# A change to a kernel

A Trainium2 kernel in Tile for eight cores. Each change is traced through the code before it is run; then its result is given, and at the end why.

## The inputs

From the reference program:

~~~python
kernel_name = 'mk_prb_d1_jaxref_r4_a3a1dd'
~~~

The reference program's inputs, by name, type and shape, before any split over the cores:

~~~text
L0_attn_x: bfloat16 [2, 2048, 256]
L0_attn_Wqk_t: bfloat16 [256, 256]
L0_attn_Wv_t: bfloat16 [256, 256]
L0_attn_Wo_t: bfloat16 [256, 256]
L0_attn_tau_t: bfloat16 [16, 1, 1]
L0_attn_Wqk_c: bfloat16 [256, 256]
L0_attn_Wv_c: bfloat16 [256, 256]
L0_attn_Wo_c: bfloat16 [256, 256]
L0_attn_tau_c: bfloat16 [8, 1, 1]
L0_attn_ln1_w: bfloat16 [256]
L0_attn_ln1_b: bfloat16 [256]
L0_attn_ln2_w: bfloat16 [256]
L0_attn_ln2_b: bfloat16 [256]
L0_attn_gamma1: bfloat16 [256]
L0_attn_gamma2: bfloat16 [256]
L0_ffn_router_W: bfloat16 [256, 8]
L0_ffn_router_b: bfloat16 [8]
L0_ffn_W1: bfloat16 [8, 256, 1024]
L0_ffn_b1: bfloat16 [8, 1024]
L0_ffn_W2: bfloat16 [8, 1024, 256]
L0_ffn_b2: bfloat16 [8, 256]
~~~

## The kernel

This version passes the check below. Parts that the changes do not touch are left out, as marked.

~~~python
import concourse.bass as bass
import concourse.tile as tile
from concourse import mybir
from concourse.libnrt import logical_to_physical_core_id
from concourse.masks import make_identity
from concourse.kernels.custom_comms.operand import get_peer_info
dt = mybir.dt
BF, F32 = dt.bfloat16, dt.float32
A = mybir.AluOpType
AF = mybir.ActivationFunctionType
AX = mybir.AxisListType
EPS = 1e-5
ALL = [list(range(8))]
def input_shard_spec():
    head4 = ("core_b", "hbm")
    return {
        "L0_attn_Wqk_t": (None, head4),
        "L0_attn_Wv_t": (None, head4),
        "L0_attn_tau_t": (head4, None, None),
    }
def kernel(tc, ins, outs):
    nc = tc.nc
    V, S, G, PE, SY = nc.vector, nc.scalar, nc.gpsimd, nc.tensor, nc.sync
# ... lines 24 to 27 left out
    with es:
        cst = es.enter_context(tc.sbuf_pool(name="cst", bufs=1))
        wk = es.enter_context(tc.sbuf_pool(name="wk", bufs=2))
        ep = es.enter_context(tc.sbuf_pool(name="ep", bufs=7))
        wpl = es.enter_context(tc.sbuf_pool(name="wpl", bufs=6))
        dr = es.enter_context(tc.tile_pool(name="dram", bufs=1, space=bass.MemoryType.DRAM))
        sp_ = es.enter_context(tc.psum_pool(name="sps", bufs=3))
        op_ = es.enter_context(tc.psum_pool(name="ops", bufs=1))
        mp_ = es.enter_context(tc.psum_pool(name="mps", bufs=1))
        def ct(shape, dtype, name):
            return cst.tile(shape, dtype, name=name)
        wide = [True]
        def misc():
            if wide[0]:
                return sp_.tile([128, 1024], F32, name="sm", tag="s")[:, 0:512]
            return mp_.tile([128, 512], F32, name="misc", tag="misc")[:]
        def miscb():
            if wide[0]:
                return sp_.tile([128, 2048], BF, name="smb", tag="s")[:, 0:1024]
            return mp_.tile([128, 1024], BF, name="miscb", tag="misc")[:]
        es.enter_context(tc.manual_schedule(engines={mybir.EngineType.PE, mybir.EngineType.Activation}))
        S.preload_act_table_set("natural_log_exp_and_others")
        idf = ct([128, 128], F32, "idf")
        make_identity(nc, idf[:])
        idb = ct([128, 128], BF, "idb")
        V.tensor_copy(idb[:], idf[:])
        epst = ct([128, 1], F32, "epst")
        G.memset(epst[:], EPS)
        warm = ct([128, 512], BF, "warm")
        V.memset(warm[:], 0.0)
        pid = SY.partition_id()
        bsel = pid // 4
        wq = ct([128, 2, 64], BF, "wq")
        S.dma_start(out=wq[:], in_=ins["L0_attn_Wqk_t"].rearrange("(k p) c -> p k c", p=128))
        wv = ct([128, 2, 64], BF, "wv")
        S.dma_start(out=wv[:], in_=ins["L0_attn_Wv_t"].rearrange("(k p) c -> p k c", p=128))
        vec8 = ct([8, 128], BF, "vec8")
        for i, n in enumerate(("ln1_w", "ln1_b", "ln2_w", "ln2_b")):
            S.dma_start(out=vec8[2 * i:2 * i + 2], in_=ins["L0_attn_" + n].rearrange("(k p) -> k p", p=128))
        tau4 = ct([128, 4], BF, "tau4")
        S.dma_start(out=tau4[:], in_=ins["L0_attn_tau_t"].rearrange("h a b -> (a b) h").broadcast_to([128, 4]))
        xt = [ct([128, 4, 256], BF, f"xt{P}") for P in range(4)]
        xv = x.rearrange("b (q c2 P t) d -> b P c2 t q d", q=4, c2=2, P=4, t=64)
        for P in range(4):
            for c2 in range(2):
                SY.dma_start(out=xt[P][64 * c2:64 * c2 + 64], in_=xv[bass.ds(bsel, 1), P, c2][0])
        xo = ct([128, 4, 256], BF, "xo")
        xv2 = x.rearrange("b (c P t) d -> b c t P d", c=8, P=4, t=64)
        for b in range(2):
            SY.dma_start(out=xo[64 * b:64 * b + 64], in_=xv2[b, bass.ds(pid, 1)][0])
        rw = ct([128, 2, 8], BF, "rw")
        SY.dma_start(out=rw[:], in_=ins["L0_ffn_router_W"].rearrange("(k p) c -> p k c", p=128))
        rb = ct([128, 8], BF, "rb")
        SY.dma_start(out=rb[:], in_=ins["L0_ffn_router_b"].rearrange("(o c) -> o c", o=1).broadcast_to([128, 8]))
        b1r = ct([64, 128], BF, "b1r")
        SY.dma_start(out=b1r[:], in_=ins["L0_ffn_b1"].rearrange("e (f p) -> (e f) p", p=128))
        b2 = ct([8, 256], BF, "b2")
        SY.dma_start(out=b2[:], in_=ins["L0_ffn_b2"][:, :])
        wqc = ct([128, 2, 256], BF, "wqc")
        SY.dma_start(out=wqc[:], in_=ins["L0_attn_Wqk_c"].rearrange("(k p) c -> p k c", p=128))
        wvc = ct([128, 2, 256], BF, "wvc")
        SY.dma_start(out=wvc[:], in_=ins["L0_attn_Wv_c"].rearrange("(k p) c -> p k c", p=128))
        woc = ct([128, 2, 256], BF, "woc")
        SY.dma_start(out=woc[:], in_=ins["L0_attn_Wo_c"].rearrange("(k p) c -> p k c", p=128))
        gam1 = ct([128, 256], BF, "gam1")
        SY.dma_start(out=gam1[:], in_=ins["L0_attn_gamma1"].rearrange("(o c) -> o c", o=1).broadcast_to([128, 256]))
        gam2 = ct([128, 256], BF, "gam2")
        SY.dma_start(out=gam2[:], in_=ins["L0_attn_gamma2"].rearrange("(o c) -> o c", o=1).broadcast_to([128, 256]))
        tauc = ct([128, 2], BF, "tauc")
        tcv = ins["L0_attn_tau_c"].rearrange("(v k) a b -> k (a b) v", k=4)
        for k in range(4):
            SY.dma_start(out=tauc[32 * k:32 * k + 32], in_=tcv[k].broadcast_to([32, 2]), allow_slow_non_contiguous=True)
        wo = ct([128, 4, 256], BF, "wo")
        V.memset(wo[:], 0.0)
        wov = ins["L0_attn_Wo_t"].rearrange("(R h d) c -> h d R c", h=4, d=16)
        for h in range(4):
            SY.dma_start(out=wo[32 * h:32 * h + 16], in_=wov[h])
        wps = misc()
        for _ in range(24):
            PE.matmul(wps, lhsT=warm[:, 0:128], rhs=warm[:], start=True, stop=True)
        def rsq(out_ap, in_ap, bias=0.0):
            t = wk.tile([128, 4], F32, name="rsqt")
            n = in_ap.shape[1]
            S.activation(t[:, 0:n], in_ap, AF.Ln, bias=bias)
            S.activation(out_ap, t[:, 0:n], AF.Exp, scale=-0.5)
# ... lines 113 to 115 left out
        V.tensor_copy(lnv[:], pv[:, 0:8])
        def lnc(i, k):
            return lnv[:, 2 * i + k:2 * i + k + 1]
        lb1 = ct([128, 2, 128], BF, "lb1")
        lb2 = ct([128, 2, 128], BF, "lb2")
        for k in range(2):
            V.tensor_copy(lb1[:, k, :], lnc(1, k).broadcast_to([128, 128]))
            V.tensor_copy(lb2[:, k, :], lnc(3, k).broadcast_to([128, 128]))
        pb = misc()
        for k in range(2):
# ... lines 126 to 128 left out
        LT, RT, VA, LR = [], [], [], []
        for P in range(4):
# ... lines 131 to 142 left out
        wp = ct([128, 2, 128], BF, "wp")
        def build_wp():
            stau = ct([128, 4], F32, "stau")
            V.tensor_scalar(stau[:], tau4[:], 1e-18, 0.5, op0=A.max, op1=A.mult)
            S.activation(stau[:], stau[:], AF.Ln)
            S.activation(stau[:], stau[:], AF.Exp, scale=0.5)
            for k in range(2):
                V.scalar_tensor_tensor(
                    wp[:, k, 0:64].rearrange("p (h d) -> p h d", d=16),
                    wq[:, k, :].rearrange("p (h d) -> p h d", d=16), lnc(0, k),
                    stau[:].unsqueeze(2).broadcast_to([128, 4, 16]), op0=A.mult, op1=A.mult)
                V.tensor_scalar(wp[:, k, 64:128], wv[:, k, :], lnc(0, k), None, op0=A.mult)
        def prep(P):
            st = wk.tile([128, 4, 6], F32, name="st")
            mv = wk.tile([128, 4, 2], F32, name="mv")
# ... lines 158 to 160 left out
            sc = wk.tile([128, 4], F32, name="sc")
# ... lines 162 to 164 left out
            nm = wk.tile([128, 4], F32, name="nm")
            V.scalar_tensor_tensor(nm[:], mv[:, :, 0], -1.0, sc[:], op0=A.mult, op1=A.mult)
            z = wk.tile([128, 4, 256], BF, name="z")
# ... lines 168 to 175 left out
            zT = wk.tile([128, 2, 512], BF, name="zT")
# ... lines 177 to 184 left out
            L, R = Lx[P % 2], Rx[P % 2]
            V.tensor_copy(L[:, :, :, 0:16], prv[:, :, 0])
            sq = wk.tile([128, 16, 16], F32, name="sq")
            Lv = L[:].rearrange("p q h d -> p (q h) d")
            Rv = R[:].rearrange("p q h d -> p (q h) d")
            G.tensor_copy(Rv[:, :, 0:16], Lv[:, :, 0:16])
            V.tensor_tensor(sq[:], Lv[:, :, 0:16], Lv[:, :, 0:16], op=A.mult)
            q2 = wk.tile([128, 16], F32, name="q2")
            V.tensor_reduce(q2[:], sq[:], axis=AX.X, op=A.add)
            V.tensor_scalar(Lv[:, :, 16], q2[:], -0.5, None, op0=A.mult)
            r1 = wk.tile([128, 16], F32, name="r1")
            V.scalar_tensor_tensor(r1[:], q2[:], -0.5, Lv[:, :, 16], op0=A.mult, op1=A.subtract)
            V.tensor_copy(Lv[:, :, 17], r1[:])
            V.tensor_tensor(Lv[:, :, 18], r1[:], Lv[:, :, 17], op=A.subtract)
            V.tensor_copy(Rv[:, :, 19:22], Lv[:, :, 16:19])
            V.tensor_tensor(VA[P][:, :, :, 0:16], prv[:, :, 1],
                            vb[:].rearrange("p (h d) -> p h d", h=4).unsqueeze(1).broadcast_to([128, 4, 4, 16]), op=A.add)
            yield 2
            pl = miscb()
            for q in range(4):
# ... lines 205 to 208 left out
        qcb = ct([128, 256], F32, "qcb")
        vcb = ct([128, 2], F32, "vcb")
        wqc2 = ct([128, 2, 256], BF, "wqc2")
        wvc2 = ct([128, 2, 256], BF, "wvc2")
        ones = ct([128, 128], F32, "ones")
        i32 = ct([128, 32], F32, "i32")
        tcs = ct([128, 4], F32, "tcs")
        def tailw():
            for R4 in range(4):
                V.tensor_mul(wo[:, R4, :], wo[:, R4, :], gam1[:])
            pb2 = misc()
            for k in range(2):
                PE.matmul(pb2[:, 0:256], lhsT=lb2[:, k, :], rhs=wqc[:, k, :], start=(k == 0), stop=(k == 1))
            V.tensor_copy(qcb[:], pb2[:, 0:256])
            yield 1
            pb3 = misc()
            for m in range(2):
                for k in range(2):
                    PE.matmul(pb3[:, m:m + 1], lhsT=wvc[:, k, m * 128:m * 128 + 128], rhs=lb2[:, k, 0:1],
                              start=(k == 0), stop=(k == 1))
            V.tensor_copy(vcb[:], pb3[:, 0:2])
            for k in range(2):
                V.tensor_scalar(wqc2[:, k, :], wqc[:, k, :], lnc(2, k), None, op0=A.mult)
                V.tensor_scalar(wvc2[:, k, :], wvc[:, k, :], lnc(2, k), None, op0=A.mult)
                V.tensor_mul(woc[:, k, :], woc[:, k, :], gam2[:])
            yield 1
            for b in range(2):
                V.tensor_scalar(tcs[:, 2 * b:2 * b + 2], tauc[:], 2048.0 ** -0.5, None, op0=A.mult)
            V.tensor_copy(i32[0:32, :], idf[0:32, 0:32])
            for k in range(1, 4):
                V.tensor_copy(i32[32 * k:32 * k + 32, :], idf[32 * k:32 * k + 32, 32 * k:32 * k + 32])
            V.memset(ones[:], 0.0)
            for k in range(4):
                V.memset(ones[32 * k:32 * k + 32, 32 * k:32 * k + 32], 1.0)
        NB, NO, SL = 16, 7, 64
        W1, W2 = ins["L0_ffn_W1"], ins["L0_ffn_W2"]
        xn = ct([128, 4, 256], F32, "xn")
        xnb = ct([128, 4, 256], BF, "xnb")
        xnT = ct([128, 2, 512], F32, "xnT")
        base = ct([128, 4, 256], F32, "base")
        gate = ct([128, 4], F32, "gate")
        posi = ct([128, 4], dt.int32, "posi")
        b1T = ct([128, NB, 8], F32, "b1T")
        exi = ct([128, NO], dt.int32, "exi")
        XD = dr.tile([NB * SL, 256], BF, name="XD")
        YD = dr.tile([NB * SL, 256], BF, name="YD")
# ... lines 255 to 257 left out
        YDv = YD[:].rearrange("(n p) d -> n p d", p=128)
        zero_dma = SY.dma_start(out=XDv, in_=zer[:].unsqueeze(1).broadcast_to([128, NB // 2, 256])).ins
        xg = ct([128, NB // 2, 256], BF, "xg")
        xgT = ct([128, NB // 2, 2, 128], BF, "xgT")
# ... lines 262 to 265 left out
        rwf = ct([128, 2, 8], F32, "rwf")
        G.iota(i8[:], pattern=[[1, 8]], base=0, channel_multiplier=0, allow_small_or_imprecise_dtypes=True)
        G.iota(rk[:], pattern=[[-1, 8]], base=8, channel_multiplier=0, allow_small_or_imprecise_dtypes=True)
        G.memset(oneb[:], 1.0)
        G.affine_select(out=triu[:], in_=oneb[:], pattern=[[1, 128]], compare_op=A.is_gt, fill=0.0, base=0, channel_multiplier=-1)
        wtiles = {}
        def wload(n):
            w1 = wpl.tile([128, 2, 1024], BF, name="w1", tag="w1")
            w2 = wpl.tile([128, 8, 256], BF, name="w2", tag="w2")
            if n < 8:
                SY.dma_start(out=w1[:], in_=W1[n].rearrange("(k p) f -> p k f", p=128))
                SY.dma_start(out=w2[:], in_=W2[n].rearrange("(f p) c -> p f c", p=128))
            else:
                r = SY.value_load(exi[0:1, n - 8:n - 7], min_val=0, max_val=7)
                SY.dma_start(out=w1[:], in_=W1.rearrange("e (k p) f -> e p k f", p=128)[bass.ds(r, 1)][0])
                SY.dma_start(out=w2[:], in_=W2.rearrange("e (f p) c -> e p f c", p=128)[bass.ds(r, 1)][0])
            wtiles[n] = (w1, w2)
        def b3(ap):
            return ap.unsqueeze(2).broadcast_to([128, 4, 8])
        def b4(ap):
            return ap.unsqueeze(1).broadcast_to([128, 4, 8])
        gd = ct([128, 4, 8], F32, "gd")
        sel = ct([128, NO, 8], F32, "sel")
        def router():
            st = wk.tile([128, 4, 6], F32, name="st")
            mv = wk.tile([128, 4, 2], F32, name="mv")
# ... lines 292 to 393 left out
            for q in range(4):
# ... lines 395 to 398 left out
                tc.add_manual_dep(si, zero_dma.name, sync, reason="rows are cleared first")
                sc_.append(si)
            rb_ = SY.dma_start(out=xg[:], in_=XDv).ins
            for si in sc_:
                tc.add_manual_dep(rb_, si.name, sync, reason="all rows are in place")
            for k in range(NO):
                wload(8 + k)
        def router_b():
            pb1 = miscb()
            PE.transpose(pb1[:, 0:64], b1r[:], idb[0:64, 0:64])
            V.tensor_copy(b1T[:, 0:8, :].rearrange("p e f -> p (e f)"), pb1[:, 0:64])
            tb = ct([128, 8, 8], F32, "tb")
            for k in range(NO):
                V.tensor_tensor(tb[:], b1T[:, 0:8, :].rearrange("p e f -> p f e"),
                                sel[:, k:k + 1, :].broadcast_to([128, 8, 8]), op=A.mult)
                V.tensor_reduce(b1T[:, 8 + k, :], tb[:], axis=AX.X, op=A.add)
            yield 1
            pgt = misc()
            for q in range(4):
                PE.transpose(pgt[0:8, q * 128:q * 128 + 128], gd[:, q, :], idf[:])
            gT = ct([8, 512], BF, "gT")
            V.tensor_copy(gT[:], pgt[0:8, :])
            yield 1
            for q2_ in range(2):
                pbb = misc()
                for i in range(2):
                    q = 2 * q2_ + i
                    PE.matmul(pbb[:, i * 256:i * 256 + 256], lhsT=gT[:, q * 128:q * 128 + 128], rhs=b2[:], start=True, stop=True)
                V.tensor_tensor(base[:, 2 * q2_:2 * q2_ + 2, :].rearrange("p q d -> p (q d)"), pbb,
                                xo[:, 2 * q2_:2 * q2_ + 2, :].rearrange("p q d -> p (q d)"), op=A.add)
                yield 1
        def moe():
            yield -6
            for n0 in (0, 4):
                px = miscb()
                for n in range(4):
                    for k in range(2):
                        PE.transpose(px[:, (2 * n + k) * 128:(2 * n + k) * 128 + 128],
                                     xg[:, n0 + n, k * 128:k * 128 + 128], idb[:])
                V.tensor_copy(xgT[:, n0:n0 + 4].rearrange("p n k t -> p (n k t)"), px)
                yield 1
            hTs = {}
            def up(n):
                w1, w2 = wtiles[n]
                hTs[n] = wk.tile([128, 8, SL], BF, name="hT", tag="hT", bufs=8)
                ph = misc()
                for f in range(8):
                    for k in range(2):
                        PE.matmul(ph[:, f * SL:f * SL + SL], lhsT=w1[:, k, f * 128:f * 128 + 128],
                                  rhs=xgT[:, n // 2, k, (n % 2) * SL:(n % 2) * SL + SL], start=(k == 0), stop=(k == 1))
                hb = wk.tile([128, 8, SL], BF, name="hb")
                V.tensor_tensor(hb[:], ph.rearrange("p (f t) -> p f t", f=8),
                                b1T[:, n, :].unsqueeze(2).broadcast_to([128, 8, SL]), op=A.add)
                V.tensor_scalar(hTs[n][:], hb[:], 0.0, None, op0=A.max)
            def down(ps):
                py = misc()
                ys = wk.tile([128, 2, 256], BF, name="ys")
                for i, p in enumerate(ps):
                    ns = [n for n in (2 * p, 2 * p + 1) if n < 8 + NO]
                    for f in range(8):
                        for n in ns:
                            j = n % 2
                            PE.matmul(py[SL * j:SL * j + SL, 256 * i:256 * i + 256], lhsT=hTs[n][:, f, :],
                                      rhs=wtiles[n][1][:, f, :], start=(f == 0), stop=(f == 7), tile_position=(0, SL * j))
                    if i + 1 < len(ps):
                        half[0] = True
                        yield 0
                        half[0] = False
                full = 2 * ps[-1] + 1 < 8 + NO
                if full:
                    V.tensor_copy(ys[:].rearrange("p n d -> p (n d)"), py)
                    SY.dma_start(out=YDv[ps[0]:ps[0] + 2].rearrange("n p d -> p n d"), in_=ys[:])
                else:
                    V.tensor_copy(ys[:, 0, :], py[:, 0:256])
                    V.tensor_copy(ys[0:SL, 1, :], py[0:SL, 256:512])
                    SY.dma_start(out=YDv[ps[0]], in_=ys[:, 0, :])
                    SY.dma_start(out=YDv[ps[1]][0:SL], in_=ys[0:SL, 1, :])
            for n in range(8 + NO):
                if n < 4:
                    G.memset(fr[n][:], 0.0)
                up(n)
                yield 1
                if n % 4 == 0 and n > 0:
                    yield from down([n // 2 - 2, n // 2 - 1])
                    yield 1
            yield from down([6, 7])
            yield 1
            for q in range(4):
                G.indirect_dma_start(out=yg[:, q, :], out_offset=None, in_=YD[:],
                                     in_offset=bass.IndirectOffsetOnAxis(ap=posi[:, q:q + 1], axis=0))
        yg = ct([128, 4, 256], BF, "yg")
        fr = [ct([128, 8, 256], BF, f"fr{P}") for P in range(4)]
        snT = [ct([128, 16, 32], BF, f"snT{i}") for i in range(2)]
        for i in range(2):
            G.memset(snT[i][:], 0.0)
        vT = ct([128, 2, 512], BF, "vT")
        gacc = ct([128, 128], F32, "gacc")
        V.memset(gacc[:], 0.0)
        q0 = ct([128, 256], BF, "q0")
        q1 = ct([128, 256], BF, "q1")
        G.memset(q0[:], 0.0)
        G.memset(q1[:], 0.0)
        TPAIRS = []
        TS = {pr_: ct([128, 4, 4, 4, 128], BF, "TS%d%d" % pr_) for pr_ in TPAIRS}
        Scur, Ecur, Ocur = {}, {}, {}
        steps = [(P, J) for P in range(4) for J in range(16) if (J // 4, P) not in TPAIRS]
        def emit_S(k, keep_warm=0):
            P, J = steps[k]
            JP, Jq = J // 4, J % 4
            s = [sp_.tile([128, 1024], F32, name="s", tag="s") for _ in range(2)]
            for _ in range(keep_warm):
                PE.matmul(s[0][:, 0:512], lhsT=warm[:, 0:128], rhs=warm[:], start=True, stop=True)
            for h in (2, 0, 3, 1):
                PE.matmul(s[h // 2][:, (h % 2) * 512:(h % 2) * 512 + 512],
                          lhsT=LT[JP][32 * h:32 * h + 32, Jq * 128:Jq * 128 + 128],
                          rhs=RT[P][32 * h:32 * h + 32, :], start=True, stop=True, tile_position=(32 * h, 0))
            Scur[k] = s
        def emit_exp(k):
            e = [ep.tile([128, 1024], BF, name="e", tag="e") for _ in range(2)]
            for i in range(2):
                S.activation(e[i][:], Scur[k][i][:], AF.Exp)
            Ecur[k] = e
        def emit_AV(k):
            P, J = steps[k]
# ... lines 523 to 525 left out
            if first:
                Ocur[P] = op_.tile([128, 512], F32, name="O", tag="O")
            O = Ocur[P]
            src = [(Pi, b) for Pi in range(P) if (Pi, P) in TPAIRS for b in range(4)] if first else []
            for h in range(4):
                PE.matmul(O[32 * h:32 * h + 32, :], lhsT=VA[JP][:, Jq, h, :],
                          rhs=Ecur[k][h // 2][:, (h % 2) * 512:(h % 2) * 512 + 512],
                          start=first, stop=last and not src, tile_position=(0, 32 * h))
            stored[P].extend(src)
            m = len(stored[P]) if last else min(len(stored[P]), 1)
            for i in range(m):
                Pi, b = stored[P].pop(0)
                for h in range(4):
                    PE.matmul(O[32 * h:32 * h + 32, :], lhsT=VA[Pi][:, b, h, :],
                              rhs=TS[(Pi, P)][:, b, h].rearrange("p q j -> p (q j)"),
                              start=False, stop=last and i == m - 1, tile_position=(0, 32 * h))
        stored = {P: [] for P in range(4)}
        def emit_T(k, half):
            P, J = steps[k]
            JP, Jq = J // 4, J % 4
            tp = miscb()
            for h in range(2):
                for b in range(4):
                    PE.transpose(tp[:, (4 * h + b) * 128:(4 * h + b) * 128 + 128],
                                 Ecur[k][half][:, h * 512 + b * 128:h * 512 + b * 128 + 128], idb[:])
            for h in range(2):
                V.tensor_copy(TS[(P, JP)][:, :, 2 * half + h, Jq, :],
                              tp[:, 512 * h:512 * h + 512].rearrange("p (b j) -> p b j", b=4))
        def finish(P, rcs):
            oT = wk.tile([128, 16, 32], F32, name="oT")
            V.transpose(oT[:].rearrange("p n d -> p (n d)"), Ocur[P][:])
            rcp = wk.tile([128, 16], F32, name="rcp")
            V.reciprocal(rcp[:], oT[:, :, 16])
            V.tensor_tensor(snT[P % 2][:, :, 0:16], oT[:, :, 0:16], rcp[:].unsqueeze(2).broadcast_to([128, 16, 16]), op=A.mult)
            snd = ct([128, 512], BF, f"snd{P}")
            V.transpose(snd[:], snT[P % 2][:].rearrange("p n d -> p (n d)"))
            rc = ct([128, 8, 64], BF, f"rc{P}")
            with tc.collective(replica_groups=ALL, shared_outs=[rc[:]], sems=1) as cc:
                (sem,) = cc.sems
                cc.remote_dma_broadcast_einops(rc[:], snd[:], remote_sem=sem, rearrange="R p (S t) -> S p R t")
                cc.wait_inc(sem, 16, acquire=[rc[:]])
            yield -5
            px = misc()
            for r in range(4):
                for b in range(2):
                    PE.matmul(px[64 * b:64 * b + 64, 0:256], lhsT=rc[:, 4 * b + r, :], rhs=wo[:, r, :],
                              start=(r == 0), stop=(r == 3), tile_position=(0, 64 * b))
            x1 = wk.tile([128, 256], F32, name="x1")
            x1s[P] = x1
            V.tensor_tensor(x1[:], px[:, 0:256], xn[:, P, :], op=A.add)
            st = wk.tile([128, 6], F32, name="st2")
            mv = wk.tile([128, 2], F32, name="mv2")
            V.bn_stats(st[:], x1[:])
            V.bn_aggr(mv[:], st[:])
            sc = wk.tile([128, 1], F32, name="sc2")
            yield 2
            rsq(sc[:], mv[:, 1:2], epst[:])
            z2 = wk.tile([128, 256], BF, name="z2")
            V.tensor_scalar(z2[:], x1[:], mv[:, 0:1], sc[:], op0=A.subtract, op1=A.mult)
            if P < 3:
                V.tensor_tensor(base[:, P, :], base[:, P, :], x1[:], op=A.add)
            yield -1
            pt = miscb()
            for k in range(2):
                PE.transpose(pt[:, k * 128:k * 128 + 128], z2[:, k * 128:k * 128 + 128], idb[:])
            z2T = wk.tile([128, 2, 128], BF, name="z2T")
            V.tensor_copy(z2T[:].rearrange("p k t -> p (k t)"), pt[:, 0:256])
            yield 1
            pq = misc()
            for k in range(2):
                PE.matmul(pq[:, 0:256], lhsT=z2T[:, k, :], rhs=wqc2[:, k, :], start=(k == 0), stop=(k == 1))
            qf = wk.tile([128, 256], BF, name="qf")
            V.tensor_tensor(qf[:], pq[:, 0:256], qcb[:], op=A.add)
            V.tensor_copy(q0[0:64, :], qf[0:64, :])
            V.tensor_copy(q1[64:128, :], qf[64:128, :])
            yield 1
            pg = misc()
            for b, qb in enumerate((q0, q1)):
                for m in range(2):
                    for k in range(4):
                        c0 = m * 128 + 32 * k
                        o0 = b * 64 + m * 32
                        PE.matmul(pg[32 * k:32 * k + 32, o0:o0 + 32], lhsT=qb[:, c0:c0 + 32], rhs=qf[:, c0:c0 + 32],
                                  start=True, stop=True, tile_position=(0, 32 * k))
            gi = V.tensor_tensor(gacc[:], gacc[:], pg[:, 0:128], op=A.add)
            last_gram.append(gi.ins)
            yield 1
            pvv = misc()
            for m in range(2):
                for k in range(2):
                    PE.matmul(pvv[:, m * 128:m * 128 + 128], lhsT=wvc2[:, k, m * 128:m * 128 + 128], rhs=z2T[:, k, :],
                              start=(k == 0), stop=(k == 1))
            for m in range(2):
                V.tensor_scalar(vT[:, m, P * 128:P * 128 + 128], pvv[:, m * 128:m * 128 + 128], vcb[:, m:m + 1], None, op0=A.add)
        last_gram, x1s, half = [], {}, [False]
        lanes = []
        def add(prio, g, ready, isprep=False):
            lanes.append([prio, ready, g, isprep])
            lanes.sort(key=lambda t: t[0])
        def advance(k, force=False, only=None):
            for ln in list(lanes):
                if only is not None and ln[0] not in only:
                    continue
                if ln[1] <= k or (force and ln[3]):
                    try:
                        if ln[0] <= 5:
                            with tc.high_priority(offset=40):
                                d = next(ln[2])
                        else:
                            d = next(ln[2])
                        ln[1] = k + abs(d)
                        if d < 0:
                            continue
                    except StopIteration:
                        lanes.remove(ln)
                    return True
            return False
        p0, p1 = prep(0), prep(1)
# ... lines 644 to 651 left out
        wide[0] = False
        add(1, p1, 0, True)
        add(2, prep(2), 0, True)
        add(3, prep(3), 2, True)
        add(5, router(), 4)
        add(6, tailw(), 14)
        moe_added = False
        emit_S(0)
        NS = len(steps)
        for k in range(NS):
            P, J = steps[k]
            emit_exp(k)
            if k + 1 < NS:
                need = max(steps[k + 1][0], steps[k + 1][1] // 4)
                while any(0 < l[0] <= need and l[3] for l in lanes):
                    advance(k, force=True)
                emit_S(k + 1)
            advance(k)
            emit_AV(k)
            if half[0]:
                advance(k, only=(7,))
            if not moe_added and not any(l[0] == 5 for l in lanes) and k > 6:
                add(6, router_b(), k + 1)
                add(7, moe(), k)
                moe_added = True
            if k == NS - 1 or steps[k + 1][0] != P:
                add(-1, finish(P, None), k)
        wide[0] = True
        k = NS
        while lanes:
            advance(k, only=(7,) if half[0] else None)
            k += 1
        with tc.issue_after(last_gram[-1]):
            V.tensor_tensor(base[:, 3, :], base[:, 3, :], x1s[3][:], op=A.add)
            for q in range(4):
                V.scalar_tensor_tensor(base[:, q, :], yg[:, q, :], gate[:, q:q + 1], base[:, q, :], op0=A.mult, op1=A.add)
        gr = ct([128, 8, 128], F32, "gr")
        with tc.collective(replica_groups=ALL, shared_outs=[gr[:]], sems=1) as cc:
            (sem,) = cc.sems
            cc.remote_dma_broadcast_einops(gr[:], gacc[:], remote_sem=sem, repeat="R p f -> S p R f")
            cc.wait_inc(sem, 16, acquire=[gr[:]])
        Gm = ct([128, 128], F32, "Gm")
        V.tensor_reduce(Gm[:], gr[:].rearrange("p r f -> p f r"), axis=AX.X, op=A.add)
        Gd = ct([128, 4, 32], F32, "Gd")
        G3 = Gm[:].rearrange("p (g d) -> p g d", d=32)
        V.tensor_tensor(Gd[:], G3, i32[:].unsqueeze(1).broadcast_to([128, 4, 32]), op=A.mult)
        pqd = misc()
        PE.matmul(pqd[:, 0:128], lhsT=ones[:], rhs=Gd[:].rearrange("p g d -> p (g d)"), start=True, stop=True)
        u = ct([128, 4, 32], F32, "u")
        V.scalar_tensor_tensor(u[:].rearrange("p g d -> p (g d)"), Gm[:], 2.0, pqd[:, 0:128], op0=A.mult, op1=A.subtract)
        V.tensor_tensor(u[:], u[:], tcs[:].unsqueeze(2).broadcast_to([128, 4, 32]), op=A.mult)
        um = ct([128, 4], F32, "um")
        V.tensor_reduce(um[:], u[:], axis=AX.X, op=A.max)
        V.tensor_tensor(u[:], u[:], um[:].unsqueeze(2).broadcast_to([128, 4, 32]), op=A.subtract)
        S.activation(u[:], u[:], AF.Exp)
        us = ct([128, 4], F32, "us")
        V.tensor_reduce(us[:], u[:], axis=AX.X, op=A.add)
        ur = ct([128, 4], F32, "ur")
        V.reciprocal(ur[:], us[:])
        ab = ct([128, 4, 32], BF, "ab")
        V.tensor_tensor(ab[:], u[:], ur[:].unsqueeze(2).broadcast_to([128, 4, 32]), op=A.mult)
        T = ct([128, 4, 256], BF, "T")
        for b in range(2):
            pT = misc()
            for m in range(2):
                for k in range(4):
                    sl = slice(32 * k, 32 * k + 32)
                    PE.matmul(pT[sl, m * 256:m * 256 + 256], lhsT=ab[sl, 2 * b + m, :], rhs=woc[sl, m, :],
                              start=True, stop=True, tile_position=(32 * k, 32 * k))
            if b:
                S.copy(T[:, 2 * b:2 * b + 2, :].rearrange("p m c -> p (m c)"), pT[:])
            else:
                V.tensor_copy(T[:, 2 * b:2 * b + 2, :].rearrange("p m c -> p (m c)"), pT[:])
        fin = ct([128, 4, 256], BF, "fin")
        for P in range(4):
            pf = misc()
            for m in range(2):
                for b in range(2):
                    c0 = P * 128 + 64 * b
                    PE.matmul(pf[64 * b:64 * b + 64, 0:256], lhsT=vT[:, m, c0:c0 + 64], rhs=T[:, 2 * b + m, :],
                              start=(m == 0), stop=(m == 1), tile_position=(0, 64 * b))
            V.tensor_tensor(fin[:, P, :], pf[:, 0:256], base[:, P, :], op=A.add)
        with tc.collective(replica_groups=ALL, shared_outs=[t[:] for t in fr], sems=4) as cc:
            for arm in tc.SwitchCoreId([mybir.EngineType.Pool]):
                rank = arm.logical % 8
                pas = [type(arm.pa).from_phys(logical_to_physical_core_id(arm.logical - rank + r, arm.node_id_4),
                                              node_id=arm.node_id_4) for r in range(8)]
                peer = get_peer_info(arm.pa, pas[0])
                for P in range(4):
                    cc.remote_dma(fr[P][:, rank, :], fin[:, P, :], remote_sem=cc.sems[P],
                                  pid=peer.peer_pid, routing_id=peer.peer_routing_id, dma_engine_mask=peer.peer_dma_mask)
                if rank == 0:
                    total = sum(bin(get_peer_info(pa, pas[0]).peer_dma_mask).count("1") for pa in pas)
                    for P in range(4):
                        cc.wait_inc(cc.sems[P], total, acquire=[fr[P][:]])
        ov = out.rearrange("b (c P t) d -> b P t c d", c=8, P=4, t=64)
        for P in range(4):
            for b in range(2):
                (SY if b else S).dma_start(out=ov[b, P], in_=fr[P][64 * b:64 * b + 64])
~~~

## The check

Each version is built for the chip and then run in the instruction-level simulator with its race detector on. The run must end, and the outputs must be finite and agree with the reference within bounds. A version can fail by a data race, a semaphore race, a deadlock, NaN or inf, wrong values, a read of memory that it has not written, or a refusal by the build. The simulator fills memory that was never written with NaN and refuses most reads of bytes that still belong to an earlier tile. Tile gives a tile its slot at its first write; tiles of one tag take their slots in the order in which the code first writes them, while other ready work may be reordered; a deadlock over slots is found when the kernel is built. The race detector takes semaphore waits and drains, with what follows from them, as order. Queue order serves between TensorE's matmuls and transposes, except in the row-tile case below; on another engine it does not order a compute instruction's write after an earlier compute instruction's read, whatever the distance. It also counts as data races, when nothing orders them, two engines on one PSUM bank and 32-partition quadrant, reads included; two matmuls from different row tiles of one tiling mode into one bank and quadrant; and two Pool instructions in which different Q7 cores both read or both write the same 16 partitions, the cores being counted from each operand's start partition. A wait on an engine's compute instruction covers its earlier compute instructions. Most reads of SBUF or PSUM bytes last written under another tensor's name are refused, padding included.

## Change 1, to the kernel above

~~~diff
--- before.py
+++ after.py
@@ -34,6 +34,10 @@
         sp_ = es.enter_context(tc.psum_pool(name="sps", bufs=3))
         op_ = es.enter_context(tc.psum_pool(name="ops", bufs=1))
         mp_ = es.enter_context(tc.psum_pool(name="mps", bufs=1))
+        def chip(arm):
+            rank = arm.logical % 8
+            return rank, [type(arm.pa).from_phys(logical_to_physical_core_id(arm.logical - rank + r, arm.node_id_4),
+                                                 node_id=arm.node_id_4) for r in range(8)]
         def ct(shape, dtype, name):
             return cst.tile(shape, dtype, name=name)
         wide = [True]
@@ -55,6 +59,7 @@
         G.memset(epst[:], EPS)
         warm = ct([128, 512], BF, "warm")
         V.memset(warm[:], 0.0)
+        vb4 = V.partition_id() // 4 * 512
         pid = SY.partition_id()
         bsel = pid // 4
         wq = ct([128, 2, 64], BF, "wq")
@@ -72,9 +77,9 @@
             for c2 in range(2):
                 SY.dma_start(out=xt[P][64 * c2:64 * c2 + 64], in_=xv[bass.ds(bsel, 1), P, c2][0])
         xo = ct([128, 4, 256], BF, "xo")
-        xv2 = x.rearrange("b (c P t) d -> b c t P d", c=8, P=4, t=64)
-        for b in range(2):
-            SY.dma_start(out=xo[64 * b:64 * b + 64], in_=xv2[b, bass.ds(pid, 1)][0])
+        xv2 = x.rearrange("b (q c2 P t) d -> (b q) c2 t P d", q=4, c2=2, P=4, t=64)
+        for c2 in range(2):
+            SY.dma_start(out=xo[64 * c2:64 * c2 + 64], in_=xv2[bass.ds(pid, 1), c2][0])
         rw = ct([128, 2, 8], BF, "rw")
         SY.dma_start(out=rw[:], in_=ins["L0_ffn_router_W"].rearrange("(k p) c -> p k c", p=128))
         rb = ct([128, 8], BF, "rb")
@@ -97,11 +102,11 @@
         tcv = ins["L0_attn_tau_c"].rearrange("(v k) a b -> k (a b) v", k=4)
         for k in range(4):
             SY.dma_start(out=tauc[32 * k:32 * k + 32], in_=tcv[k].broadcast_to([32, 2]), allow_slow_non_contiguous=True)
-        wo = ct([128, 4, 256], BF, "wo")
+        wo = ct([128, 8, 256], BF, "wo")
         V.memset(wo[:], 0.0)
         wov = ins["L0_attn_Wo_t"].rearrange("(R h d) c -> h d R c", h=4, d=16)
         for h in range(4):
-            SY.dma_start(out=wo[32 * h:32 * h + 16], in_=wov[h])
+            SY.dma_start(out=wo[32 * h:32 * h + 16, bass.ds(bsel * 4, 4), :], in_=wov[h])
         wps = misc()
         for _ in range(24):
             PE.matmul(wps, lhsT=warm[:, 0:128], rhs=warm[:], start=True, stop=True)
@@ -212,10 +217,10 @@
         wvc2 = ct([128, 2, 256], BF, "wvc2")
         ones = ct([128, 128], F32, "ones")
         i32 = ct([128, 32], F32, "i32")
-        tcs = ct([128, 4], F32, "tcs")
+        tcs = ct([128, 2], F32, "tcs")
         def tailw():
-            for R4 in range(4):
-                V.tensor_mul(wo[:, R4, :], wo[:, R4, :], gam1[:])
+            for R8 in range(8):
+                G.tensor_mul(wo[:, R8, :], wo[:, R8, :], gam1[:])
             pb2 = misc()
             for k in range(2):
                 PE.matmul(pb2[:, 0:256], lhsT=lb2[:, k, :], rhs=wqc[:, k, :], start=(k == 0), stop=(k == 1))
@@ -232,8 +237,7 @@
                 V.tensor_scalar(wvc2[:, k, :], wvc[:, k, :], lnc(2, k), None, op0=A.mult)
                 V.tensor_mul(woc[:, k, :], woc[:, k, :], gam2[:])
             yield 1
-            for b in range(2):
-                V.tensor_scalar(tcs[:, 2 * b:2 * b + 2], tauc[:], 2048.0 ** -0.5, None, op0=A.mult)
+            V.tensor_scalar(tcs[:], tauc[:], 2048.0 ** -0.5, None, op0=A.mult)
             V.tensor_copy(i32[0:32, :], idf[0:32, 0:32])
             for k in range(1, 4):
                 V.tensor_copy(i32[32 * k:32 * k + 32, :], idf[32 * k:32 * k + 32, 32 * k:32 * k + 32])
@@ -428,7 +432,6 @@
                                 xo[:, 2 * q2_:2 * q2_ + 2, :].rearrange("p q d -> p (q d)"), op=A.add)
                 yield 1
         def moe():
-            yield -6
             for n0 in (0, 4):
                 px = miscb()
                 for n in range(4):
@@ -486,18 +489,20 @@
             for q in range(4):
                 G.indirect_dma_start(out=yg[:, q, :], out_offset=None, in_=YD[:],
                                      in_offset=bass.IndirectOffsetOnAxis(ap=posi[:, q:q + 1], axis=0))
+            yield -1
+            for q in range(4):
+                V.scalar_tensor_tensor(base[:, q, :], yg[:, q, :], gate[:, q:q + 1], base[:, q, :], op0=A.mult, op1=A.add)
         yg = ct([128, 4, 256], BF, "yg")
         fr = [ct([128, 8, 256], BF, f"fr{P}") for P in range(4)]
+        snd = [ct([128, 1024], BF, f"snd{i}") for i in range(2)]
+        for i in range(2):
+            G.memset(snd[i][:], 0.0)
         snT = [ct([128, 16, 32], BF, f"snT{i}") for i in range(2)]
         for i in range(2):
             G.memset(snT[i][:], 0.0)
         vT = ct([128, 2, 512], BF, "vT")
-        gacc = ct([128, 128], F32, "gacc")
+        gacc = ct([128, 64], F32, "gacc")
         V.memset(gacc[:], 0.0)
-        q0 = ct([128, 256], BF, "q0")
-        q1 = ct([128, 256], BF, "q1")
-        G.memset(q0[:], 0.0)
-        G.memset(q1[:], 0.0)
         TPAIRS = []
         TS = {pr_: ct([128, 4, 4, 4, 128], BF, "TS%d%d" % pr_) for pr_ in TPAIRS}
         Scur, Ecur, Ocur = {}, {}, {}
@@ -557,19 +562,16 @@
             rcp = wk.tile([128, 16], F32, name="rcp")
             V.reciprocal(rcp[:], oT[:, :, 16])
             V.tensor_tensor(snT[P % 2][:, :, 0:16], oT[:, :, 0:16], rcp[:].unsqueeze(2).broadcast_to([128, 16, 16]), op=A.mult)
-            snd = ct([128, 512], BF, f"snd{P}")
-            V.transpose(snd[:], snT[P % 2][:].rearrange("p n d -> p (n d)"))
-            rc = ct([128, 8, 64], BF, f"rc{P}")
+            V.transpose(snd[P % 2][:, bass.ds(vb4, 512)], snT[P % 2][:].rearrange("p n d -> p (n d)"))
+            rc = ct([128, 8, 128], BF, f"rc{P}")
             with tc.collective(replica_groups=ALL, shared_outs=[rc[:]], sems=1) as cc:
                 (sem,) = cc.sems
-                cc.remote_dma_broadcast_einops(rc[:], snd[:], remote_sem=sem, rearrange="R p (S t) -> S p R t")
+                cc.remote_dma_broadcast_einops(rc[:], snd[P % 2][:], remote_sem=sem, rearrange="R p (S t) -> S p R t")
                 cc.wait_inc(sem, 16, acquire=[rc[:]])
             yield -5
             px = misc()
-            for r in range(4):
-                for b in range(2):
-                    PE.matmul(px[64 * b:64 * b + 64, 0:256], lhsT=rc[:, 4 * b + r, :], rhs=wo[:, r, :],
-                              start=(r == 0), stop=(r == 3), tile_position=(0, 64 * b))
+            for r in range(8):
+                PE.matmul(px[:, 0:256], lhsT=rc[:, r, :], rhs=wo[:, r, :], start=(r == 0), stop=(r == 7))
             x1 = wk.tile([128, 256], F32, name="x1")
             x1s[P] = x1
             V.tensor_tensor(x1[:], px[:, 0:256], xn[:, P, :], op=A.add)
@@ -596,18 +598,14 @@
                 PE.matmul(pq[:, 0:256], lhsT=z2T[:, k, :], rhs=wqc2[:, k, :], start=(k == 0), stop=(k == 1))
             qf = wk.tile([128, 256], BF, name="qf")
             V.tensor_tensor(qf[:], pq[:, 0:256], qcb[:], op=A.add)
-            V.tensor_copy(q0[0:64, :], qf[0:64, :])
-            V.tensor_copy(q1[64:128, :], qf[64:128, :])
             yield 1
             pg = misc()
-            for b, qb in enumerate((q0, q1)):
-                for m in range(2):
-                    for k in range(4):
-                        c0 = m * 128 + 32 * k
-                        o0 = b * 64 + m * 32
-                        PE.matmul(pg[32 * k:32 * k + 32, o0:o0 + 32], lhsT=qb[:, c0:c0 + 32], rhs=qf[:, c0:c0 + 32],
-                                  start=True, stop=True, tile_position=(0, 32 * k))
-            gi = V.tensor_tensor(gacc[:], gacc[:], pg[:, 0:128], op=A.add)
+            for m in range(2):
+                for k in range(4):
+                    c0 = m * 128 + 32 * k
+                    PE.matmul(pg[32 * k:32 * k + 32, m * 32:m * 32 + 32], lhsT=qf[:, c0:c0 + 32], rhs=qf[:, c0:c0 + 32],
+                              start=True, stop=True, tile_position=(0, 32 * k))
+            gi = V.tensor_tensor(gacc[:], gacc[:], pg[:, 0:64], op=A.add)
             last_gram.append(gi.ins)
             yield 1
             pvv = misc()
@@ -672,7 +670,7 @@
                 advance(k, only=(7,))
             if not moe_added and not any(l[0] == 5 for l in lanes) and k > 6:
                 add(6, router_b(), k + 1)
-                add(7, moe(), k)
+                add(7, moe(), max(k, 28))
                 moe_added = True
             if k == NS - 1 or steps[k + 1][0] != P:
                 add(-1, finish(P, None), k)
@@ -683,59 +681,56 @@
             k += 1
         with tc.issue_after(last_gram[-1]):
             V.tensor_tensor(base[:, 3, :], base[:, 3, :], x1s[3][:], op=A.add)
-            for q in range(4):
-                V.scalar_tensor_tensor(base[:, q, :], yg[:, q, :], gate[:, q:q + 1], base[:, q, :], op0=A.mult, op1=A.add)
-        gr = ct([128, 8, 128], F32, "gr")
+        gr = ct([128, 4, 64], F32, "gr")
         with tc.collective(replica_groups=ALL, shared_outs=[gr[:]], sems=1) as cc:
-            (sem,) = cc.sems
-            cc.remote_dma_broadcast_einops(gr[:], gacc[:], remote_sem=sem, repeat="R p f -> S p R f")
-            cc.wait_inc(sem, 16, acquire=[gr[:]])
-        Gm = ct([128, 128], F32, "Gm")
+            for arm in tc.SwitchCoreId([mybir.EngineType.Pool]):
+                rank, pas = chip(arm)
+                grp = range(rank // 4 * 4, rank // 4 * 4 + 4)
+                for r in grp:
+                    peer = get_peer_info(arm.pa, pas[r])
+                    cc.remote_dma(gr[:, rank % 4, :], gacc[:], remote_sem=cc.sems[0], pid=peer.peer_pid,
+                                  routing_id=peer.peer_routing_id, dma_engine_mask=peer.peer_dma_mask)
+                cc.wait_inc(cc.sems[0], sum(bin(get_peer_info(pas[r], arm.pa).peer_dma_mask).count("1") for r in grp),
+                            acquire=[gr[:]])
+        Gm = ct([128, 64], F32, "Gm")
         V.tensor_reduce(Gm[:], gr[:].rearrange("p r f -> p f r"), axis=AX.X, op=A.add)
-        Gd = ct([128, 4, 32], F32, "Gd")
-        G3 = Gm[:].rearrange("p (g d) -> p g d", d=32)
-        V.tensor_tensor(Gd[:], G3, i32[:].unsqueeze(1).broadcast_to([128, 4, 32]), op=A.mult)
+        Gd = ct([128, 2, 32], F32, "Gd")
+        V.tensor_tensor(Gd[:], Gm[:].rearrange("p (g d) -> p g d", d=32), i32[:].unsqueeze(1).broadcast_to([128, 2, 32]), op=A.mult)
         pqd = misc()
-        PE.matmul(pqd[:, 0:128], lhsT=ones[:], rhs=Gd[:].rearrange("p g d -> p (g d)"), start=True, stop=True)
-        u = ct([128, 4, 32], F32, "u")
-        V.scalar_tensor_tensor(u[:].rearrange("p g d -> p (g d)"), Gm[:], 2.0, pqd[:, 0:128], op0=A.mult, op1=A.subtract)
-        V.tensor_tensor(u[:], u[:], tcs[:].unsqueeze(2).broadcast_to([128, 4, 32]), op=A.mult)
-        um = ct([128, 4], F32, "um")
+        PE.matmul(pqd[:, 0:64], lhsT=ones[:], rhs=Gd[:].rearrange("p g d -> p (g d)"), start=True, stop=True)
+        u = ct([128, 2, 32], F32, "u")
+        V.scalar_tensor_tensor(u[:].rearrange("p g d -> p (g d)"), Gm[:], 2.0, pqd[:, 0:64], op0=A.mult, op1=A.subtract)
+        V.tensor_tensor(u[:], u[:], tcs[:].unsqueeze(2).broadcast_to([128, 2, 32]), op=A.mult)
+        um = ct([128, 2], F32, "um")
         V.tensor_reduce(um[:], u[:], axis=AX.X, op=A.max)
-        V.tensor_tensor(u[:], u[:], um[:].unsqueeze(2).broadcast_to([128, 4, 32]), op=A.subtract)
+        V.tensor_tensor(u[:], u[:], um[:].unsqueeze(2).broadcast_to([128, 2, 32]), op=A.subtract)
         S.activation(u[:], u[:], AF.Exp)
-        us = ct([128, 4], F32, "us")
+        us = ct([128, 2], F32, "us")
         V.tensor_reduce(us[:], u[:], axis=AX.X, op=A.add)
-        ur = ct([128, 4], F32, "ur")
+        ur = ct([128, 2], F32, "ur")
         V.reciprocal(ur[:], us[:])
-        ab = ct([128, 4, 32], BF, "ab")
-        V.tensor_tensor(ab[:], u[:], ur[:].unsqueeze(2).broadcast_to([128, 4, 32]), op=A.mult)
-        T = ct([128, 4, 256], BF, "T")
-        for b in range(2):
+        ab = ct([128, 2, 32], BF, "ab")
+        V.tensor_tensor(ab[:], u[:], ur[:].unsqueeze(2).broadcast_to([128, 2, 32]), op=A.mult)
+        T = ct([128, 2, 256], BF, "T")
+        for m in range(2):
             pT = misc()
-            for m in range(2):
-                for k in range(4):
-                    sl = slice(32 * k, 32 * k + 32)
-                    PE.matmul(pT[sl, m * 256:m * 256 + 256], lhsT=ab[sl, 2 * b + m, :], rhs=woc[sl, m, :],
-                              start=True, stop=True, tile_position=(32 * k, 32 * k))
-            if b:
-                S.copy(T[:, 2 * b:2 * b + 2, :].rearrange("p m c -> p (m c)"), pT[:])
+            for k in range(4):
+                sl = slice(32 * k, 32 * k + 32)
+                PE.matmul(pT[sl, 0:256], lhsT=ab[sl, m, :], rhs=woc[sl, m, :],
+                          start=True, stop=True, tile_position=(32 * k, 32 * k))
+            if m:
+                S.copy(T[:, m, :], pT[:, 0:256])
             else:
-                V.tensor_copy(T[:, 2 * b:2 * b + 2, :].rearrange("p m c -> p (m c)"), pT[:])
+                V.tensor_copy(T[:, m, :], pT[:, 0:256])
         fin = ct([128, 4, 256], BF, "fin")
         for P in range(4):
             pf = misc()
             for m in range(2):
-                for b in range(2):
-                    c0 = P * 128 + 64 * b
-                    PE.matmul(pf[64 * b:64 * b + 64, 0:256], lhsT=vT[:, m, c0:c0 + 64], rhs=T[:, 2 * b + m, :],
-                              start=(m == 0), stop=(m == 1), tile_position=(0, 64 * b))
+                PE.matmul(pf[:, 0:256], lhsT=vT[:, m, P * 128:P * 128 + 128], rhs=T[:, m, :], start=(m == 0), stop=(m == 1))
             V.tensor_tensor(fin[:, P, :], pf[:, 0:256], base[:, P, :], op=A.add)
         with tc.collective(replica_groups=ALL, shared_outs=[t[:] for t in fr], sems=4) as cc:
             for arm in tc.SwitchCoreId([mybir.EngineType.Pool]):
-                rank = arm.logical % 8
-                pas = [type(arm.pa).from_phys(logical_to_physical_core_id(arm.logical - rank + r, arm.node_id_4),
-                                              node_id=arm.node_id_4) for r in range(8)]
+                rank, pas = chip(arm)
                 peer = get_peer_info(arm.pa, pas[0])
                 for P in range(4):
                     cc.remote_dma(fr[P][:, rank, :], fin[:, P, :], remote_sem=cc.sems[P],
@@ -744,7 +739,7 @@
                     total = sum(bin(get_peer_info(pa, pas[0]).peer_dma_mask).count("1") for pa in pas)
                     for P in range(4):
                         cc.wait_inc(cc.sems[P], total, acquire=[fr[P][:]])
-        ov = out.rearrange("b (c P t) d -> b P t c d", c=8, P=4, t=64)
+        ov = out.rearrange("b (q c2 P t) d -> P c2 t (b q) d", q=4, c2=2, P=4, t=64)
         for P in range(4):
-            for b in range(2):
-                (SY if b else S).dma_start(out=ov[b, P], in_=fr[P][64 * b:64 * b + 64])
+            for c2 in range(2):
+                (SY if c2 else S).dma_start(out=ov[P, c2], in_=fr[P][64 * c2:64 * c2 + 64])
~~~

### Trace

1. Hunks in order.
 - `chip(arm)`: helper returning rank and eight addresses.
 - `vb4 = V.partition_id() // 4 * 512`: register value on VectorE.
 - `xo`/`xv2`: each core owns 128 positions of one batch per P, instead of 64 of both.
 - `wo`: [128,8,256], loaded at `bass.ds(bsel * 4, 4)`.
 - `tailw`: eight `G.tensor_mul` on `wo`; `tcs` becomes [128,2].
 - `moe`: `yield -6` removed; after the gathers a `yield -1` and four additions into `base`.
 - `snd`: two [128,1024] tiles, zeroed; `q0`, `q1` gone; `gacc` [128,64].
 - `finish`: transpose to a dynamic slice, `rc` [128,8,128], eight full matmuls, Gram from `qf` alone.
 - `moe` ready at `max(k, 28)`; the tail's `base` loop removed.
 - `gr` [128,4,64], sent by `remote_dma` to four cores.
 - Softmax tail, `T`, `pT`, `pf` halved; output view changed.

2. Token layout. `xt` loads q, c2, P, t, so a column of the 512-wide block is q*128 + c2*64 + t. `xo` now takes row pid of `(b q)`; partition 64*c2+t holds position c2, t of that q. For pid 0: b=0, q=0; pid 5: b=1, q=1; pid 7: b=1, q=3. b's stride is four q strides, so `(b q)` is one regular dimension. Each slice is [64,4,256], as the destination. The output view `P c2 t (b q) d` gives [64,8,256], matching `fr[P][64*c2:...]`, with `fr`'s middle index being rank = 4b+q. Both ends agree.

3. Do the exchanged columns go to the right core? `snd` has 1024 columns, S=8, t=128. Core 0 has `vb4`=0 and fills 0..511, read by receivers 0..3. Core 5 has 512 and fills 512..1023, read by 4..7. The largest end is 512+512=1024, inside the tile. Receiver 5 takes columns 640..767: block q=1 from senders 4..7, and zeros from 0..3. These zeros come from `G.memset(snd[i][:], 0.0)` and are never overwritten, as a core always writes the same half. Receiver 5's `wo` holds weights in slots 4..7 and zeros from `V.memset(wo[:], 0.0)` in 0..3. The sum over r=0..7 is the former four-term sum plus 0*0. Finite and right.

4. Is `snd` reused safely? The old code had one `snd{P}` per P; now P=0 and P=2 share `snd[0]`, and P=1 and P=3 share `snd[1]`. `cc.wait_inc(sem, 16, acquire=[rc[:]])` counts arrivals at this core, so it does not itself prove that sends to the other seven have been read. The overwrite is `V.transpose(snd[P % 2][:, bass.ds(vb4, 512)], ...)`, about 32 steps later (k=15 against k=47); distance alone orders nothing. However `snd[P % 2][:]` is passed to the broadcast as a tile operand inside the Tile program, and Tile records write-after-read from each instruction's operands and inserts the semaphores. The later transpose names the same tile, so the edge exists through that operand. How a remote send reports its finished read is not printed; this is the residual risk rather than a shown fault.

5. `wo` legality and order. DMA writes partitions 32h..32h+15 at a free offset of 0 or 4*256 elements; `wov[h]` is [16,4,256]. Memset precedes in code on overlapping bytes. `G.tensor_mul` has SBUF operands only, so GpSimd's lack of PSUM access does not matter; every operand starts at partition 0, so each Q7 core keeps its own 16 partitions. Is the scaling traced before `px` reads `wo`? `tailw` is ready at 14; `finish(0)` enters at k=15, runs its first part at 16 and yields -5, which lets `advance` continue to other lanes. Its next part is due at 21. The step sequence of `tailw` up to there is unchanged from the passing kernel: the same two `yield 1`, and `moe` ranks below it.

6. `moe` scheduling. `router_b` enters at priority 6 with ready k+1, `moe` at 7 with ready max(k,28). The scan meets `router_b` before `moe`; each `yield 1` makes it due again on the next step, so `moe` cannot overtake it, and `b1T` is written before `up(0)` reads it. `base` is first written in `router_b`, so the additions at the end of `moe` cannot be traced before that. The `yield -1` sets ready k+1 and keeps the lane; a later `advance` runs it out. `half[0]` is False by then, since it is reset after each `yield 0`. For q<3 the additions of `x1` and of gate*yg commute; for q=3 `x1s[3]` is added after the loop. The gathers write all four slices of `yg` before the reads, an ordinary tile dependency. No addition is lost or doubled, as the tail's loop is removed.

7. Matmuls. `px[:, 0:256]` is 1 KiB, within one bank, start at r=0 and stop at r=7. The Gram writes rows 32k..32k+31, columns 0..31 and 32..63; all of `pg[:, 0:64]` is written. It contracts 128 partitions of `qf`, now one batch, so the masks `q0`/`q1` are not needed. All use row tile 0 with a full column of rows. Each group in a bank and quadrant is one start/stop matmul, so clearing bits hurts none. `pT` uses tile (32k,32k): each row tile writes its own quadrant, and the Trainium skill's PSUM page lets different quadrants of one bank be accessed at once. `pT[:, 0:256]` is exactly what is read by `S.copy` or `V.tensor_copy`. `pf` sums m=0,1 over full rows.

8. Gram exchange. Core 5: grp = 4..7; it writes slot 1 of `gr` on each of 4..7, itself included. Each receiver gets four slots 0..3, all of `gr`. It waits for the sum over senders of bits in `get_peer_info(pas[r], arm.pa)`, sender first and receiver second. The sender's mask is `get_peer_info(arm.pa, pas[r])`: the same ordered pair. That is also the form of the passing gather, `get_peer_info(pa, pas[0])`. One semaphore, one final wait for the whole total; a partial total cannot satisfy it. The wait is in every arm, so every core acquires `gr`. Closed by the matching pair.

9. Tail shapes. `Gm` 64 = 2*32; `i32`, `tcs`, `um`, `ur` broadcast to [128,2,32]; `ones` sums within 32-blocks. `ab[sl, m, :]` is [32,32], `woc[sl, m, :]` [32,256]. `tcs[:]` takes all of `tauc`, both [128,2]. Sum over the group's four cores is one batch's Gram, with 2048 positions as before.

10. Space. `wo` +2 KiB, `rc` +4 KiB, `snd` unchanged at 4 KiB; `gr` -3 KiB, `q0`/`q1` -1 KiB, `T` -1 KiB, the rest about -1 KiB. Net growth is near zero.

11. Lines of `router`, `prep` and `emit_AV` are left out; 512 tokens per core still hold. No fault follows from any step. The riskiest access is the overwrite of `snd[P % 2]` at P=2 and P=3, closed by Tile's tracking of the tile operand in `remote_dma_broadcast_einops`. The forecast is a pass, with a data race there as the main alternative.

Verdict before the run: it passes the check (chance of passing: 75 in 100).

### Result

The version failed with a semaphore race.

~~~text
concourse.bass_interp.WorkerRaceCondition: Worker process crashed during simulation: 1 (exit code 1), 2 (exit code 1), 3 (exit code 1), 4 (exit code 1)
Worker 1 raised bass_rust.SemaphoreRace: core 5 (I-5157) increments semaphore 255:monotonic_255 from 80 to 82 and is ordered neither after Pool (I-2568)'s wait for it >= 80 nor after core 0 (I-2545) (incremented it to 66), core 5 (I-2545) (incremented it to 68), core 7 (I-2545) (incremented it to 70), core 6 (I-2545) (incremented it to 72), core 1 (I-2545) (incremented it to 74), core 3 (I-2545) (incremented it to 76), core 4 (I-2545) (incremented it to 78), core 2 (I-2545) (incremented it to 80), which that wait counted: on hardware it may land first and be what that wait saw instead.
(The other workers' errors are in this exception's `raised`, and on stderr.)
~~~

## Trying a fix

The message names one semaphore that all eight cores raise by 2: I-2545 takes it from 64 to 80, and Pool's I-2568 waits for 80. Four `rc` collectives account for 64, so I-2545 is likely the ready signal of the `gr` collective. I-5157, beyond the switch arms, is then the signal for `fr`. Before the change every core received every core's `gr` data, sent after the sender's wait. Now `for r in grp` gives core 5 data from cores 4 to 7 only. Core 0, the victim, may still be at I-2568 when core 5 signals again. One repair is to supply an arrival from all eight cores. The broadcast restores it without an extra collective; each core reduces its own batch's four slots. The `rc` exchanges are already all-to-all.

~~~diff
--- before.py
+++ after.py
@@ -60,5 +60,6 @@
         warm = ct([128, 512], BF, "warm")
         V.memset(warm[:], 0.0)
-        vb4 = V.partition_id() // 4 * 512
+        vbat = V.partition_id() // 4
+        vb4 = vbat * 512
         pid = SY.partition_id()
         bsel = pid // 4
@@ -682,17 +683,11 @@
         with tc.issue_after(last_gram[-1]):
             V.tensor_tensor(base[:, 3, :], base[:, 3, :], x1s[3][:], op=A.add)
-        gr = ct([128, 4, 64], F32, "gr")
+        gr = ct([128, 8, 64], F32, "gr")
         with tc.collective(replica_groups=ALL, shared_outs=[gr[:]], sems=1) as cc:
-            for arm in tc.SwitchCoreId([mybir.EngineType.Pool]):
-                rank, pas = chip(arm)
-                grp = range(rank // 4 * 4, rank // 4 * 4 + 4)
-                for r in grp:
-                    peer = get_peer_info(arm.pa, pas[r])
-                    cc.remote_dma(gr[:, rank % 4, :], gacc[:], remote_sem=cc.sems[0], pid=peer.peer_pid,
-                                  routing_id=peer.peer_routing_id, dma_engine_mask=peer.peer_dma_mask)
-                cc.wait_inc(cc.sems[0], sum(bin(get_peer_info(pas[r], arm.pa).peer_dma_mask).count("1") for r in grp),
-                            acquire=[gr[:]])
+            (sem,) = cc.sems
+            cc.remote_dma_broadcast_einops(gr[:], gacc[:], remote_sem=sem, repeat="R p f -> S p R f")
+            cc.wait_inc(sem, 16, acquire=[gr[:]])
         Gm = ct([128, 64], F32, "Gm")
-        V.tensor_reduce(Gm[:], gr[:].rearrange("p r f -> p f r"), axis=AX.X, op=A.add)
+        V.tensor_reduce(Gm[:], gr[:].rearrange("p r f -> p f r")[:, :, bass.ds(vbat * 4, 4)], axis=AX.X, op=A.add)
         Gd = ct([128, 2, 32], F32, "Gd")
         V.tensor_tensor(Gd[:], Gm[:].rearrange("p (g d) -> p g d", d=32), i32[:].unsqueeze(1).broadcast_to([128, 2, 32]), op=A.mult)
~~~

Eight senders each add 2, so the count of 16 holds, and an arrival from each core again shows that it has passed its ready wait. This is the pair of collectives that passed before the change. `gr` grows by 1 KiB but stays below its former 4 KiB. Slots 0 to 3 or 4 to 7 hold exactly one batch. The risks are the register-held slice in `V.tensor_reduce` and wrong values in the halved tail, which the race may have hidden. Chance of passing: 84 in 100.

The patched version passed the check.

The pass confirms that an arrival from all eight cores before `Gm` supplies the missing order; the patched version was not run on a chip. The patch cures the fault and keeps the halved Gram, but gives up the group-only send: each core again sends `gacc` to all eight, and half of `gr` goes unread. That the signals are ready signals stays unproven. No other printed exchange needs mending.

## Why change 1 failed

The rule comes from the message: a remote increment must follow an earlier wait on its semaphore, or the increments that the wait counted. Before the change, the removed all-core broadcast of `gacc` kept it, as each core's `gr` hung on all eight.

On a chip only the checker objects, likely: the message warns of an early landing, but the late increment comes long after the counted ones, and no printed line shows it overtaking.

The trace in hindsight. Step 8 went wrong. It closed on "The sender's mask is `get_peer_info(arm.pa, pas[r])`: the same ordered pair" and on "One semaphore, one final wait for the whole total; a partial total cannot satisfy it". The arithmetic within the one exchange was checked; what the exchange did for the order of the collectives around it was not. Nor is `cc.wait_inc` itself a wait there: by default it only declares a count.

The diff showed the loss: the removed broadcast made every core hear from all eight, while the new `grp` spans four, and a gather from all eight cores to core 0 follows. Asking what tells core 5 that cores 0 to 3 have finished their earlier waits finds no line in the new Gram exchange.

Step 11's "No fault follows from any step" fell with step 8, and it named `snd[P % 2]` reuse as the riskiest access. The patched version keeps that reuse unchanged and passes, so the check does not fault it. The space figures of step 10 recount correctly.

To carry over. When an all-core exchange is narrowed to a group while all-core collectives stand before and after it, check that each later remote increment still follows each receiving core's earlier wait on that semaphore, or the increments that wait counted, not only whether the group's own count adds up.
